# A change to a kernel

A Trainium2 kernel in raw Bass. Each change is traced through the code before it is run; then its result is given, and at the end why.

## The inputs

The reference program's inputs, by name, type and shape:

~~~text
L0_attn_x: float32 [1, 1024, 256]
L0_attn_w_qkv: float32 [256, 768]
L0_attn_w_out: float32 [256, 256]
L0_attn_decay_param: float32 [16]
L0_ffn_router_w: float32 [8, 256]
L0_ffn_w_gate_up: float32 [8, 256, 1024]
L0_ffn_w_down: float32 [8, 512, 256]
L0_ffn_shared_gate_up: float32 [256, 1024]
L0_ffn_shared_down: float32 [512, 256]
~~~

## The kernel

This version passes the check below.

~~~python
from contextlib import ExitStack
import concourse.bass as bass
from concourse import mybir
ALU = mybir.AluOpType
ACT = mybir.ActivationFunctionType
AX = mybir.AxisListType
F32 = mybir.dt.float32
F32R = mybir.dt.float32r
BF16 = mybir.dt.bfloat16
I32 = mybir.dt.int32
P = 128
HEADS = 16
EPS_LN = 1e-5
EPS_DEN = 1e-6
SLOTS = 144
HS = SLOTS // 2
WARM = 14
def build(nc, x, w_qkv, w_out, decay_param, router_w, w_gate_up, w_down, shared_gate_up, shared_down, out):
    _, T, D = x.shape
    E, _, F2 = w_gate_up.shape
    F = F2 // 2
    NT = T // P
    KC = D // P
    FC = F // P
    NH = T // 512
    TH = NT // NH
    HC = HEADS // KC
    HD = D // HEADS
    TILES = (T + E * (SLOTS - 1)) // SLOTS
    STEPS = (T - 1) // SLOTS
    ROWS = (TILES + 3) * SLOTS
    x_rows = x.rearrange("a (i p) d -> p (a i) d", p=P)
    out_rows = out.rearrange("a (i p) d -> p (a i) d", p=P)
    sorted_rows = nc.dram_tensor("sorted_rows", (ROWS, D), F32, kind="Internal").ap()
    rden_rows = nc.dram_tensor("rden_rows", (NT * D, P), F32, kind="Internal").ap()
    den_rows = nc.dram_tensor("den_rows", (NT * HEADS, P), F32, kind="Internal").ap()
    with ExitStack() as ctx:
        def sb(name, shape, dt):
            return ctx.enter_context(nc.sbuf_tensor(name, shape, dt))
        def sem(name):
            return ctx.enter_context(nc.semaphore(name))
        ident = sb("ident", [P, P], F32)
        before = sb("before", [P, P], BF16)
        ones = sb("ones", [P, P], BF16)
        nothing = sb("nothing", [P, P], BF16)
        eps = sb("eps", [P, 1], F32)
        root_eps = sb("root_eps", [P, 1], F32)
        head_of = sb("head_of", [P, KC, HEADS], F32)
        head_r = sb("head_r", [P, KC, HEADS], F32R)
        spread = sb("spread", [HEADS, KC, P], F32)
        em = sb("em", [P, E], F32)
        em_int = sb("em_int", [P, E], I32)
        steps_int = sb("steps_int", [P, E, STEPS + 1], I32)
        steps = sb("steps", [P, E, STEPS + 1], F32)
        restart = sb("restart", [P, E, NT], F32)
        ones8 = sb("ones8", [P, E], F32)
        ZK = 16
        ZW = ROWS * D // P // ZK
        zeros = sb("zeros", [P, ZW], F32)
        x_sb = sb("x_sb", [P, NT, D], F32)
        xn = sb("xn", [P, NT, D], F32)
        bn = sb("bn", [P, NT, 6], F32)
        mv = sb("mv", [P, NT, 2], F32)
        ve = sb("ve", [P, NT], F32)
        sd = sb("sd", [P, NT], F32)
        rs = sb("rs", [P, NT], F32)
        rt = sb("rt", [P, NT], F32)
        rstd = sb("rstd", [P, NT], F32)
        shift = sb("shift", [P, NT], F32)
        xT_hi = sb("xT_hi", [P, KC, T], F32R)
        xT_lo = sb("xT_lo", [P, KC, T], F32R)
        router = sb("router", [E, D], F32)
        rT = sb("rT", [P, KC, 2, E], F32R)
        logits = sb("logits", [P, E, NT], F32)
        top = sb("top", [P, NT], F32)
        is_top = sb("is_top", [P, E, NT], F32)
        cand = sb("cand", [P, E, NT], F32)
        first = sb("first", [P, NT], F32)
        chosen = sb("chosen", [P, E, NT], BF16)
        upto = sb("upto", [P, E, NT], F32)
        pos = sb("pos", [P, E, NT], F32)
        over = sb("over", [P, E, STEPS + 1], F32)
        tiles_of = sb("tiles_of", [P, E], F32)
        tiles_upto = sb("tiles_upto", [P, E], F32)
        base = sb("base", [P, E], F32)
        slot = sb("slot", [P, NT], F32)
        slot_row = sb("slot_row", [P, NT], I32)
        plan = sb("plan", [1, E], I32)
        gexp = sb("gexp", [P, NT], F32)
        gone = sb("gone", [P, NT], F32)
        gate = sb("gate", [P, NT], F32)
        wqkv = sb("wqkv", [P, KC, 3 * D], F32)
        wqkv_hi = sb("wqkv_hi", [P, KC, 3 * D], F32R)
        wqkv_lo = sb("wqkv_lo", [P, KC, 3 * D], F32R)
        wout = sb("wout", [P, KC, D], F32)
        dec_h = sb("dec_h", [HEADS, 1], F32)
        dec_in = sb("dec_in", [HEADS, 1], F32)
        dec_e = sb("dec_e", [HEADS, 1], F32)
        dec_1 = sb("dec_1", [HEADS, 1], F32)
        decay = sb("decay", [P, KC], F32)
        ez = sb("ez", [P, 2, 512], F32)
        rz = sb("rz", [P, 2, 512], F32)
        q_sb = sb("q_sb", [P, KC, T], F32)
        ksum = sb("ksum", [P, KC, T], F32)
        kvsum = sb("kvsum", [P, KC, T], F32)
        den = sb("den", [NT * HEADS, P], F32)
        rden = sb("rden", [NT * HEADS, P], F32)
        att_hi = sb("att_hi", [P, KC, T], F32R)
        att_lo = sb("att_lo", [P, KC, T], F32R)
        sgu = sb("sgu", [P, KC, F2], F32)
        sgu_hi = sb("sgu_hi", [P, KC, F2], F32R)
        sgu_lo = sb("sgu_lo", [P, KC, F2], F32R)
        sdn = sb("sdn", [P, FC, D], F32)
        hT_hi = [sb(f"hT_hi{n}", [P, FC, 512], F32R) for n in range(NH)]
        hT_lo = [sb(f"hT_lo{n}", [P, FC, 512], F32R) for n in range(NH)]
        gu = [sb(f"gu{p}", [P, KC, F2], F32) for p in range(2)]
        dn = [sb(f"dn{p}", [P, FC, D], F32) for p in range(2)]
        xgT = sb("xgT", [P, KC, SLOTS], F32)
        yT = sb("yT", [P, KC, SLOTS], F32)
        yrow = sb("yrow", [HS, 2, D], F32)
        early = wqkv[:, :, :].rearrange("p c n -> p (c n)")
        xg = early[0:HS, 0:2 * D].rearrange("p (j d) -> p j d", j=2)
        hr = early[:, 2 * D:2 * D + FC * SLOTS].rearrange("p (f s) -> p f s", f=FC)
        lrow = early[0:2 * E, 0:T].rearrange("p (n t) -> p n t", n=NH)
        second_hi = wqkv_hi[:, :, :].rearrange("p c n -> p (c n)")
        second_lo = wqkv_lo[:, :, :].rearrange("p c n -> p (c n)")
        sdn_hi = second_hi[:, 0:FC * D].rearrange("p (f d) -> p f d", f=FC)
        sdn_lo = second_lo[:, 0:FC * D].rearrange("p (f d) -> p f d", f=FC)
        wout_hi = second_hi[:, FC * D:(FC + KC) * D].rearrange("p (c d) -> p c d", c=KC)
        wout_lo = second_lo[:, FC * D:(FC + KC) * D].rearrange("p (c d) -> p c d", c=KC)
        h_sb = sgu[:, 0, :].rearrange("p (b t) -> p b t", b=2)
        den_h = sgu[0:HEADS, 1, :]
        qk_hi, qk_lo = att_hi, att_lo
        act_sb = rz
        silu_early = early[:, 2 * D:].rearrange("p (b t) -> p b t", b=2)
        def silu_of(k):
            return (act_sb if k == LAST else silu_early)[:, k % 2, :]
        rspread = ksum
        y_tok = q_sb[:, :, :].rearrange("p c (j d) -> p (c j) d", d=D)
        ps = ctx.enter_context(nc.psum_tensor("ps", [P, 8, 512], F32))
        ROUTE = 6
        logit_ps = ps[:, 7, 0:NT * 2 * E].rearrange("p (i h e) -> p e i h", h=2, e=E)
        rank_ps = ps[:, ROUTE, 128:128 + NT * E]
        count_ps = ps[:, ROUTE, 192:192 + NT * E]
        s_x = [sem(f"s_x{n}") for n in range(2 * NH)]
        s_router = sem("s_router")
        s_dec = sem("s_dec")
        s_decp = sem("s_decp")
        s_wk = sem("s_wk")
        s_wv = sem("s_wv")
        s_wq = sem("s_wq")
        s_wout = sem("s_wout")
        s_sgu = sem("s_sgu")
        s_sdn = sem("s_sdn")
        s_gu = [sem(f"s_gu{p}") for p in range(2)]
        s_dn = [sem(f"s_dn{p}") for p in range(2)]
        s_zero = sem("s_zero")
        s_const = sem("s_const")
        s_var = sem("s_var")
        s_sd = sem("s_sd")
        s_rstd = sem("s_rstd")
        s_xn = sem("s_xn")
        s_xna = sem("s_xna")
        s_xT = sem("s_xT")
        s_rT = sem("s_rT")
        s_rhi = sem("s_rhi")
        s_rlo = sem("s_rlo")
        s_xhi = sem("s_xhi")
        s_xlo = sem("s_xlo")
        s_lrow = sem("s_lrow")
        s_lcopy = sem("s_lcopy")
        s_logit = sem("s_logit")
        s_top = sem("s_top")
        s_gexp = sem("s_gexp")
        s_chosen = sem("s_chosen")
        s_rank = sem("s_rank")
        s_slot = sem("s_slot")
        s_plan = sem("s_plan")
        s_xs = sem("s_xs")
        s_scatter = sem("s_scatter")
        s_whk = sem("s_whk")
        s_whq = sem("s_whq")
        s_whv = sem("s_whv")
        s_wlk = sem("s_wlk")
        s_wlv = sem("s_wlv")
        s_wlq = sem("s_wlq")
        s_dece = sem("s_dece")
        s_dech = sem("s_dech")
        s_decay = sem("s_decay")
        s_relu = sem("s_relu")
        s_qkv = sem("s_qkv")
        s_er = sem("s_er")
        s_k = sem("s_k")
        s_kv = sem("s_kv")
        s_ks = sem("s_ks")
        s_kvs = sem("s_kvs")
        s_q = sem("s_q")
        s_qkv_sum = sem("s_qkv_sum")
        s_qk = sem("s_qk")
        s_qkh = sem("s_qkh")
        s_qkl = sem("s_qkl")
        s_den = sem("s_den")
        s_rden = sem("s_rden")
        s_denc = sem("s_denc")
        s_denst = sem("s_denst")
        s_denld = sem("s_denld")
        s_rdram = sem("s_rdram")
        s_spread = sem("s_spread")
        s_att = sem("s_att")
        s_atth = sem("s_atth")
        s_attl = sem("s_attl")
        s_shi = sem("s_shi")
        s_slo = sem("s_slo")
        s_phi = sem("s_phi")
        s_plo = sem("s_plo")
        s_sg = sem("s_sg")
        s_ss = sem("s_ss")
        s_sh = sem("s_sh")
        s_shh = sem("s_shh")
        s_shl = sem("s_shl")
        s_xg0 = sem("s_xg0")
        s_xg = sem("s_xg")
        s_xgT = sem("s_xgT")
        s_xgc = sem("s_xgc")
        s_gup = sem("s_gup")
        s_silu = sem("s_silu")
        s_hr = sem("s_hr")
        s_down = sem("s_down")
        s_yT = sem("s_yT")
        s_yback = sem("s_yback")
        s_yrow = sem("s_yrow")
        s_ystore = sem("s_ystore")
        s_stored = sem("s_stored")
        s_gather = [sem(f"s_gather{i}") for i in range(NT)]
        s_acc = sem("s_acc")
        s_sum = sem("s_sum")
        s_fin = sem("s_fin")
        s_out = sem("s_out")
        s_dve = sem("s_dve")
        block = ctx.enter_context(nc.Block())
        gu_dram = w_gate_up.rearrange("e (c p) n -> e p c n", p=P)
        dn_dram = w_down.rearrange("e (c p) n -> e p c n", p=P)
        LAST = NH * FC - 1
        gate_bank = [4, 0, 2, 4, 0, 2, 4, 2]
        den_bank = [7, 4]
        bank_user = {3: 0, 4: 1, 5: 2, 6: 3}
        def three(o, w_hi, w_lo, m_hi, m_lo, start, stop):
            nc.tensor.matmul(o, w_hi, m_hi, start=start, stop=False)
            nc.tensor.matmul(o, w_hi, m_lo, start=False, stop=False)
            return nc.tensor.matmul(o, w_lo, m_hi, start=False, stop=stop)
        @block.sync
        def _(sp):
            def x_load(n):
                two = slice(2 * n, 2 * n + 2)
                sp.dma_start(x_sb[:, two, :], x_rows[:, two, :]).then_inc(s_x[n], 16)
            def w_load(j, s_w):
                cols = slice(j * D, (j + 1) * D)
                sp.dma_start(wqkv[:, :, cols], w_qkv.rearrange("(c p) n -> p c n", p=P)[:, :, cols]).then_inc(s_w, 16)
            x_load(0)
            x_load(1)
            w_load(1, s_wk)
            sp.wait_ge(s_x[1], 16)
            w_load(2, s_wv)
            x_load(2)
            x_load(3)
            w_load(0, s_wq)
            sp.wait_ge(s_wq, 16)
            sp.dma_start(sgu[:, :, :], shared_gate_up.rearrange("(c p) n -> p c n", p=P)).then_inc(s_sgu, 16)
            sp.wait_ge(s_const, 1)
            sp.dma_start(sorted_rows.rearrange("r d -> (r d)").rearrange("(p k w) -> p k w", p=P, k=ZK),
                         zeros[:, :].unsqueeze(1).broadcast_to([P, ZK, ZW])).then_inc(s_zero, 16)
            sp.dma_start(sdn[:, :, :], shared_down.rearrange("(c p) n -> p c n", p=P)).then_inc(s_sdn, 16)
            sp.dma_start(wout[:, :, :], w_out.rearrange("(c p) n -> p c n", p=P)).then_inc(s_wout, 16)
            for e in range(2):
                sp.dma_start(gu[e][:, :, :], gu_dram[e]).then_inc(s_gu[e], 16)
                sp.dma_start(dn[e][:, :, :], dn_dram[e]).then_inc(s_dn[e], 16)
            ends = []
            def sorted_load(t):
                sp.dma_start(xg, sorted_rows[bass.ds(t * SLOTS + SLOTS, SLOTS), :].rearrange("(j p) d -> p j d", p=HS)).then_inc(s_xg, 16)
            def rows_of(e):
                ends.append(sp.value_load(plan[0:1, e:e + 1], min_val=e + 1, max_val=TILES))
                with sp.Fori(ends[e - 1] if e else 0, ends[e]) as t:
                    sp.wait_ge(s_xgT, t + 2)
                    sorted_load(t + 2)
            def refill(e):
                p = e % 2
                rows_of(e)
                done = ends[e]
                sp.wait_ge(s_gup, 2 * done)
                sp.dma_start(gu[p][:, :, :], gu_dram[e + 2]).then_inc(s_gu[p], 16)
                sp.wait_ge(s_down, done)
                sp.dma_start(dn[p][:, :, :], dn_dram[e + 2]).then_inc(s_dn[p], 16)
            sp.wait_ge(s_scatter, 16 * NT)
            sp.wait_ge(s_wlk, 1)
            sp.wait_ge(s_wlv, 1)
            sp.wait_ge(s_wlq, 1)
            sp.dma_start(xg, sorted_rows[SLOTS:2 * SLOTS, :].rearrange("(j p) d -> p j d", p=HS)).then_inc(s_xg0, 16)
            sp.wait_ge(s_plan, 1)
            sp.wait_ge(s_xgT, 1)
            sp.dma_start(xg, sorted_rows[2 * SLOTS:3 * SLOTS, :].rearrange("(j p) d -> p j d", p=HS)).then_inc(s_xg, 16)
            for e in range(4):
                refill(e)
            sp.wait_ge(s_rdram, 16)
            for c in range(KC):
                sp.dma_start(rspread[:, c, :].rearrange("p (i t) -> p i t", i=NT),
                             rden_rows.rearrange("(i c p) t -> c p i t", c=KC, p=P)[c]).then_inc(s_spread, 16)
            for e in range(4, E - 2):
                refill(e)
            for e in range(E - 2, E):
                rows_of(e)
            sp.wait_ge(s_xg, 16 * ends[7] + 16)
            for i in range(NT):
                sp.wait_ge(s_fin, i + 1)
                sp.dma_start(out_rows[:, i, :], x_sb[:, i, :]).then_inc(s_out, 16)
            sp.wait_ge(s_out, 16 * NT)
        @block.gpsimd
        def _(pool):
            pool.memset(eps[:, :], EPS_LN)
            pool.memset(zeros[:, :], 0.0).then_inc(s_const, 1)
            pool.memset(ident[:, :], 0.0).then_inc(s_const, 1)
            pool.memset(ones[:, :], 1.0).then_inc(s_const, 1)
            pool.memset(nothing[:, :], 0.0)
            pool.memset(head_of[:, :, :], 1.0).then_inc(s_const, 1)
            pool.memset(spread[:, :, :], 1.0).then_inc(s_const, 1)
            pool.wait_ge(s_const, 5)
            pool.affine_select(out=ident[:, :], in_=ident[:, :], compare_op=ALU.not_equal, fill=1.0,
                               base=0, pattern=[[-1, P]], channel_multiplier=1).then_inc(s_const, 1)
            pool.affine_select(out=before[:, :], in_=nothing[:, :], compare_op=ALU.is_gt, fill=-1.0,
                               base=0, pattern=[[1, P]], channel_multiplier=-1).then_inc(s_const, 1)
            pool.affine_select(out=head_of[:, :, :], in_=head_of[:, :, :], compare_op=ALU.is_ge, fill=0.0,
                               base=0, pattern=[[P, KC], [-HD, HEADS]], channel_multiplier=1).then_inc(s_const, 1)
            pool.affine_select(out=spread[:, :, :], in_=spread[:, :, :], compare_op=ALU.is_ge, fill=0.0,
                               base=0, pattern=[[P, KC], [1, P]], channel_multiplier=-HD).then_inc(s_const, 1)
            pool.wait_ge(s_const, 9)
            pool.affine_select(out=head_of[:, :, :], in_=head_of[:, :, :], compare_op=ALU.is_ge, fill=0.0,
                               base=HD - 1, pattern=[[-P, KC], [HD, HEADS]], channel_multiplier=-1).then_inc(s_const, 1)
            pool.affine_select(out=spread[:, :, :], in_=spread[:, :, :], compare_op=ALU.is_ge, fill=0.0,
                               base=HD - 1, pattern=[[-P, KC], [-1, P]], channel_multiplier=HD).then_inc(s_const, 1)
            pool.iota(em_int[:, :], pattern=[[1, E]], base=-E, channel_multiplier=0).then_inc(s_const, 1)
            pool.iota(steps_int[:, :, :], pattern=[[0, E], [SLOTS, STEPS + 1]], base=0,
                      channel_multiplier=0).then_inc(s_const, 1)
            pool.memset(restart[:, :, :], 1.0).then_inc(s_const, 1)
            pool.memset(ones8[:, :], 1.0).then_inc(s_const, 1)
            pool.memset(yT[:, :, :], 0.0).then_inc(s_yT, 1)
            pool.memset(yrow[:, :, :], 0.0).then_inc(s_yrow, 1)
            pool.wait_ge(s_const, 15)
            pool.memset(restart[:, :, 0:1], 0.0).then_inc(s_const, 1)
            pool.tensor_copy(em[:, :], em_int[:, :]).then_inc(s_const, 1)
            pool.tensor_copy(steps[:, :, 1:], steps_int[:, :, 1:]).then_inc(s_const, 1)
            pool.memset(steps[:, :, 0:1], -1.0).then_inc(s_const, 1)
            pool.tensor_copy(head_r[:, :, :], head_of[:, :, :]).then_inc(s_const, 1)
            pool.wait_ge(s_whq, 1)
            pool.tensor_tensor(wqkv_lo[:, :, 0:D], wqkv[:, :, 0:D], wqkv_hi[:, :, 0:D].bitcast(F32), ALU.subtract).then_inc(s_wlq, 1)
            pool.wait_ge(s_zero, 16)
            pool.wait_ge(s_yrow, 1)
            pool.dma_start(sorted_rows[0:SLOTS, :].rearrange("(j p) d -> p j d", p=HS), yrow[:, :, :]).then_inc(s_ystore, 16)
            pool.wait_ge(s_slot, 1)
            for i in range(NT):
                pool.wait_ge(s_xs, i + 1)
                pool.indirect_dma_start(sorted_rows, bass.IndirectOffsetOnAxis(ap=slot_row[:, i:i + 1], axis=0),
                                        xn[:, i, :], None).then_inc(s_scatter, 16)
            pool.wait_ge(s_plan, 1)
            total = pool.value_load(plan[0:1, E - 1:E], min_val=E, max_val=TILES)
            with pool.Fori(0, total) as t:
                pool.wait_ge(s_yrow, t + 2)
                pool.dma_start(sorted_rows[bass.ds(t * SLOTS, SLOTS), :].rearrange("(j p) d -> p j d", p=HS), yrow[:, :, :]).then_inc(s_ystore, 16)
            pool.wait_ge(s_yrow, total + 2)
            pool.dma_start(sorted_rows[bass.ds(total * SLOTS, SLOTS), :].rearrange("(j p) d -> p j d", p=HS), yrow[:, :, :]).then_inc(s_ystore, 16)
            pool.wait_ge(s_qkv_sum, KC)
            pool.wait_ge(s_ystore, 16 * total + 32)
            pool.sem_inc(s_stored, 1)
            pool.wait_ge(s_stored, 1)
            for i in range(NT):
                pool.indirect_dma_start(y_tok[:, i, :], None, sorted_rows,
                                        bass.IndirectOffsetOnAxis(ap=slot_row[:, i:i + 1], axis=0)).then_inc(s_gather[i], 16)
            for i in range(NT):
                pool.wait_ge(s_gather[i], 16)
        @block.scalar
        def _(act):
            A = nc.scalar.activation
            def norm(n):
                act.wait_ge(s_rstd, n + 1)
                for i in range(n * TH + (3, 2)[n], (n + 1) * TH):
                    A(xn[:, i, :], x_sb[:, i, :], ACT.Identity, scale=rstd[:, i:i + 1], bias=shift[:, i:i + 1]).then_inc(s_xna, 1)
            def x_hi(n):
                act.wait_ge(s_xT, TH * (n + 1))
                for c in range(KC):
                    A(xT_hi[:, c, n * 512:(n + 1) * 512], ps[:, 4 + c, :], ACT.Copy).then_inc(s_xhi, 1)
            act.dma_start(router[:, :], router_w).then_inc(s_router, 16)
            act.dma_start(dec_in[:, :], decay_param.rearrange("(h o) -> h o", o=1)).then_inc(s_dec, 16)
            act.wait_ge(s_const, 1)
            A(root_eps[:, :], eps[:, :], ACT.Sqrt)
            act.wait_ge(s_var, 1)
            A(sd[:, 0:TH], mv[:, 0:TH, 1], ACT.Sqrt, bias=eps[:, 0:1]).then_inc(s_sd, 1)
            act.wait_ge(s_wk, 16)
            A(wqkv_hi[:, :, D:2 * D], wqkv[:, :, D:2 * D], ACT.Copy).then_inc(s_whk, 1)
            norm(0)
            act.wait_ge(s_rT, 1)
            A(rT[:, :, 0, :], ps[:, 7, 0:KC * E].rearrange("p (c e) -> p c e", e=E), ACT.Copy).then_inc(s_rhi, 1)
            x_hi(0)
            act.wait_ge(s_wv, 16)
            A(wqkv_hi[:, :, 2 * D:3 * D], wqkv[:, :, 2 * D:3 * D], ACT.Copy).then_inc(s_whv, 1)
            act.wait_ge(s_wq, 16)
            A(wqkv_hi[:, :, 0:D], wqkv[:, :, 0:D], ACT.Copy).then_inc(s_whq, 1)
            act.wait_ge(s_var, 2)
            A(sd[:, TH:NT], mv[:, TH:NT, 1], ACT.Sqrt, bias=eps[:, 0:1]).then_inc(s_sd, 1)
            norm(1)
            act.wait_ge(s_dec, 16)
            A(dec_e[:, :], dec_in[:, :], ACT.Exp, scale=-1.0).then_inc(s_dece, 1)
            x_hi(1)
            def scale_tokens(tiles):
                act.wait_ge(s_xT, NT)
                act.wait_ge(s_slot, 1)
                for i in tiles:
                    A(xn[:, i, :], xn[:, i, :], ACT.Identity, scale=gate[:, i:i + 1]).then_inc(s_xs, 1)
            for a in range(2 * NH):
                for j, t in ((0, 3 * a), (1, 3 * a + 2)):
                    act.wait_ge(s_qkv, t + 1)
                    if a >= 1:
                        act.wait_ge((s_k, s_q)[j], a)
                    A(rz[:, j, :], ps[:, t % 4, :], ACT.Relu, scale=-1.0).then_inc(s_relu, 1)
                    act.wait_ge(s_relu, 2 * a + j + 1)
                    A(ez[:, j, :], rz[:, j, :], ACT.Exp, scale=-1.0).then_inc(s_er, 1)
                    if t == 2:
                        act.wait_ge(s_wlk, 1)
                        act.wait_ge(s_wlv, 1)
                        act.wait_ge(s_wlq, 1)
                        act.wait_ge(s_lrow, NH)
                        A(lrow[:, 1, :], ps[0:2 * E, ROUTE, :], ACT.Copy).then_inc(s_lcopy, 1)
                    if t in (2, 5):
                        c = t // 3
                        act.wait_ge(s_sgu, 16)
                        A(sgu_hi[:, c, :], sgu[:, c, :], ACT.Copy).then_inc(s_shi, 1)
                    if t == 5:
                        act.wait_ge(s_top, 1)
                        A(gexp[:, :], top[:, :], ACT.Exp, scale=-1.0).then_inc(s_gexp, 1)
                    if t in (8, 9):
                        scale_tokens({8: range(0, 3), 9: range(3, NT)}[t])
            def sorted_copy(done, bank):
                act.wait_ge(s_xgT, done)
                A(xgT[:, :, :], ps[:, bank, 0:KC * SLOTS].rearrange("p (c s) -> p c s", c=KC), ACT.Copy).then_inc(s_xgc, 1)
            def hidden_hi(k):
                act.wait_ge(s_sh, k + 1)
                A(hT_hi[k // FC][:, k % FC, :], h_sb[:, k % 2, :], ACT.Copy).then_inc(s_shh, 1)
            ends = []
            def read_end(e):
                ends.append(act.value_load(plan[0:1, e:e + 1], min_val=e + 1, max_val=TILES))
            def gate_silu(k):
                act.wait_ge(s_sg, 2 * k + 1)
                if k >= 2:
                    act.wait_ge(s_sh, k - 1)
                A(silu_of(k), ps[:, gate_bank[k], :], ACT.Silu).then_inc(s_ss, 1)
            act.wait_ge(s_plan, 1)
            for k in range(LAST):
                gate_silu(k)
                if k < 6:
                    read_end((0, 1, 2, 3, 6, 7)[k])
                if k == FC - 1:
                    act.wait_ge(s_sdn, 16)
                    A(sdn_hi, sdn[:, :, :], ACT.Copy).then_inc(s_phi, 1)
                if k == FC:
                    act.wait_ge(s_wout, 16)
                    A(wout_hi, wout[:, :, :], ACT.Copy).then_inc(s_phi, 1)
                if k == LAST - 1:
                    sorted_copy(1, 7)
                if k >= 1:
                    hidden_hi(k - 1)
            hidden_hi(LAST - 1)
            one_, two, three_, four, seven, total = ends
            def expert_tiles(begin, end):
                with act.Fori(begin, end) as t:
                    for h in range(2):
                        act.wait_ge(s_gup, 2 * t + (h + 1))
                        A(act_sb[:, h, 0:2 * SLOTS], ps[:, 2 * h, 0:2 * SLOTS], ACT.Silu).then_inc(s_silu, 1)
                    sorted_copy(t + 2, 4)
                    act.wait_ge(s_down, t + 1)
                    A(yT[:, :, :], ps[:, 5:7, 0:SLOTS], ACT.Copy).then_inc(s_yT, 1)
            def qk_high(n):
                act.wait_ge(s_qk, NH * KC)
                for c in range(KC):
                    A(qk_hi[:, c, n * 512:(n + 1) * 512], ksum[:, c, n * 512:(n + 1) * 512], ACT.Copy).then_inc(s_qkh, 1)
            def den_copy(n):
                act.wait_ge(s_den, n + 1)
                A(den_h[:, n * 512:(n + 1) * 512], ps[0:HEADS, den_bank[n], :], ACT.Copy).then_inc(s_denc, 1)
            expert_tiles(0, one_)
            qk_high(0)
            qk_high(1)
            expert_tiles(one_, two)
            den_copy(0)
            den_copy(1)
            act.wait_ge(s_denc, NH)
            act.dma_start(den_rows.rearrange("(i h) t -> h i t", h=HEADS), den_h.rearrange("h (i t) -> h i t", t=P)).then_inc(s_denst, 16)
            expert_tiles(two, three_)
            act.wait_ge(s_denst, 16)
            act.dma_start(den[:, :], den_rows).then_inc(s_denld, 16)
            expert_tiles(three_, four)
            act.wait_ge(s_rden, 1)
            act.dma_start(rden_rows.rearrange("(q d) t -> q d t", d=HD), rden[:, :].unsqueeze(1).broadcast_to([NT * HEADS, HD, P])).then_inc(s_rdram, 16)
            expert_tiles(four, seven)
            for c in range(KC):
                act.wait_ge(s_att, c + 1)
                A(att_hi[:, c, :], kvsum[:, c, :], ACT.Copy).then_inc(s_atth, 1)
            expert_tiles(seven, total)
            gate_silu(LAST)
            hidden_hi(LAST)
        @block.vector
        def _(dve):
            steps_done = [0]
            def mark(ins):
                steps_done[0] += 1
                ins.then_inc(s_dve, 1)
                return steps_done[0]
            def need(step):
                dve.wait_ge(s_dve, step)
            def link(ins):
                need(mark(ins))
            V = nc.vector
            def statistics(i):
                if i % 2 == 0:
                    dve.wait_ge(s_x[i // 2], 16)
                return V.bn_stats(bn[:, i, :], x_sb[:, i, :])
            def variances(n):
                for i in range(n * TH, (n + 1) * TH):
                    ins = V.bn_aggr(mv[:, i, :], bn[:, i, :])
                ins.then_inc(s_var, 1)
                dve.wait_ge(s_var, n + 1)
                h = slice(n * TH, (n + 1) * TH)
                V.tensor_scalar(ve[:, h], mv[:, h, 1], EPS_LN, None, ALU.add)
            def normalise(n):
                h = slice(n * TH, (n + 1) * TH)
                dve.wait_ge(s_sd, n + 1)
                link(V.reciprocal(rs[:, h], sd[:, h]))
                link(V.scalar_tensor_tensor(rt[:, h], rs[:, h], -0.5, rs[:, h], ALU.mult, ALU.mult))
                link(V.tensor_tensor(rt[:, h], rt[:, h], ve[:, h], ALU.mult))
                link(V.scalar_tensor_tensor(rstd[:, h], rt[:, h], 1.5, rs[:, h], ALU.add, ALU.mult))
                V.scalar_tensor_tensor(shift[:, h], mv[:, h, 0], -1.0, rstd[:, h], ALU.mult, ALU.mult).then_inc(s_rstd, 1)
                for i in range(n * TH, n * TH + (3, 2)[n]):
                    V.tensor_scalar(xn[:, i, :], x_sb[:, i, :], mv[:, i, 0:1], rstd[:, i:i + 1], ALU.subtract, ALU.mult).then_inc(s_xn, 1)
            def x_lo(n):
                cols = slice(n * 512, (n + 1) * 512)
                for c in range(KC):
                    dve.wait_ge(s_xhi, 2 * n + c + 1)
                    V.tensor_tensor(xT_lo[:, c, cols], ps[:, 4 + c, :], xT_hi[:, c, cols].bitcast(F32), ALU.subtract).then_inc(s_xlo, 1)
            def w_lo(j):
                cols = slice(j * D, (j + 1) * D)
                return V.tensor_tensor(wqkv_lo[:, :, cols], wqkv[:, :, cols], wqkv_hi[:, :, cols].bitcast(F32), ALU.subtract)
            em_b = em[:, :].unsqueeze(2).broadcast_to([P, E, NT])
            flat = "p e i -> p (e i)"
            def choose():
                dve.wait_ge(s_logit, 1)
                link(V.tensor_reduce(logits[:, :, :], logit_ps, AX.X, ALU.add))
                V.tensor_reduce(top[:, :], logits[:, :, :].rearrange("p e i -> p i e"), AX.X, ALU.max).then_inc(s_top, 1)
                dve.wait_ge(s_top, 1)
                link(V.tensor_tensor(is_top[:, :, :], logits[:, :, :], top[:, :].unsqueeze(1).broadcast_to([P, E, NT]), ALU.is_equal))
                dve.wait_ge(s_const, 19)
                link(V.tensor_tensor(cand[:, :, :], is_top[:, :, :], em_b, ALU.mult))
                link(V.tensor_reduce(first[:, :], cand[:, :, :].rearrange("p e i -> p i e"), AX.X, ALU.min))
                V.tensor_tensor(chosen[:, :, :], em_b, first[:, :].unsqueeze(1).broadcast_to([P, E, NT]), ALU.is_equal).then_inc(s_chosen, 1)
            def place():
                dve.wait_ge(s_rank, 1)
                up = mark(V.tensor_tensor_scan(upto[:, :, :].rearrange(flat), restart[:, :, :].rearrange(flat), count_ps, 0.0, ALU.mult, ALU.add))
                dve.wait_ge(s_gexp, 1)
                one = mark(V.tensor_scalar(gone[:, :], gexp[:, :], 1.0, None, ALU.add))
                need(up)
                more = mark(V.tensor_tensor(over[:, :, :], upto[:, :, NT - 1:NT].broadcast_to([P, E, STEPS + 1]), steps[:, :, :], ALU.is_gt))
                at = mark(V.tensor_tensor(pos[:, :, :].rearrange(flat), upto[:, :, :].rearrange(flat), rank_ps, ALU.add))
                need(more)
                own = mark(V.tensor_reduce(tiles_of[:, :], over[:, :, :], AX.X, ALU.add))
                need(one)
                V.reciprocal(gate[:, :], gone[:, :])
                need(own)
                link(V.tensor_tensor_scan(tiles_upto[:, :], ones8[:, :], tiles_of[:, :], 0.0, ALU.mult, ALU.add))
                link(V.tensor_tensor(base[:, :], tiles_upto[:, :], tiles_of[:, :], ALU.subtract))
                need(at)
                link(V.scalar_tensor_tensor(pos[:, :, :], base[:, :].unsqueeze(2).broadcast_to([P, E, NT]), float(SLOTS), pos[:, :, :], ALU.mult, ALU.add))
                link(V.tensor_tensor(pos[:, :, :], pos[:, :, :], chosen[:, :, :], ALU.mult))
                link(V.tensor_reduce(slot[:, :], pos[:, :, :].rearrange("p e i -> p i e"), AX.X, ALU.add))
                V.tensor_scalar(slot_row[:, :], slot[:, :], float(SLOTS), None, ALU.add).then_inc(s_slot, 1)
                V.tensor_copy(plan[:, :], tiles_upto[0:1, :]).then_inc(s_plan, 1)
            for i in range(TH):
                ins = statistics(i)
            link(ins)
            variances(0)
            normalise(0)
            dve.wait_ge(s_whk, 1)
            w_lo(1).then_inc(s_wlk, 1)
            for i in range(TH, TH + 2):
                statistics(i)
            x_lo(0)
            dve.wait_ge(s_rhi, 1)
            V.tensor_tensor(rT[:, :, 1, :], ps[:, 7, 0:KC * E].rearrange("p (c e) -> p c e", e=E),
                            rT[:, :, 0, :].bitcast(F32), ALU.subtract).then_inc(s_rlo, 1)
            dve.wait_ge(s_whv, 1)
            w_lo(2).then_inc(s_wlv, 1)
            for i in range(TH + 2, NT):
                ins = statistics(i)
            link(ins)
            variances(1)
            normalise(1)
            dve.wait_ge(s_dece, 1)
            link(V.tensor_scalar(dec_1[:, :], dec_e[:, :], 1.0, None, ALU.add))
            V.reciprocal(dec_h[:, :], dec_1[:, :]).then_inc(s_dech, 1)
            dve.wait_ge(s_wlk, 1)
            dve.wait_ge(s_wlv, 1)
            dve.wait_ge(s_wlq, 1)
            dve.wait_ge(s_lrow, 1)
            V.tensor_copy(lrow[:, 0, :], ps[0:2 * E, ROUTE, :]).then_inc(s_lcopy, 1)
            x_lo(1)
            def half(a):
                return a % 2, slice(a // 2 * 512, (a // 2 + 1) * 512)
            for a in range(2 * NH):
                c, cols = half(a)
                dve.wait_ge(s_er, 2 * a + 1)
                V.scalar_tensor_tensor(ksum[:, c, cols], ps[:, (3 * a) % 4, :], 1.0, ez[:, 0, :], ALU.add, ALU.max).then_inc(s_k, 1)
                dve.wait_ge(s_qkv, 3 * a + 2)
                dve.wait_ge(s_k, a + 1)
                V.tensor_tensor(kvsum[:, c, cols], ksum[:, c, cols], ps[:, (3 * a + 1) % 4, :], ALU.mult).then_inc(s_kv, 1)
                dve.wait_ge(s_er, 2 * a + 2)
                V.scalar_tensor_tensor(q_sb[:, c, cols], ps[:, (3 * a + 2) % 4, :], 1.0, ez[:, 1, :], ALU.add, ALU.max).then_inc(s_q, 1)
                if a == 0:
                    choose()
                if a == 1:
                    place()
                if a == KC:
                    for h in range(KC):
                        dve.wait_ge(s_shi, h + 1)
                        V.tensor_tensor(sgu_lo[:, h, :], sgu[:, h, :], sgu_hi[:, h, :].bitcast(F32), ALU.subtract).then_inc(s_slo, 1)
                    dve.wait_ge(s_decp, 1)
                    V.tensor_copy(decay[:, :], ps[:, 7, 256:256 + KC]).then_inc(s_decay, 1)
            def k_scan(a):
                c, cols = half(a)
                dve.wait_ge(s_kv, a + 1)
                dve.wait_ge(s_decay, 1)
                if a >= KC:
                    dve.wait_ge(s_ks, a - KC + 1)
                V.tensor_tensor_scan(ksum[:, c, cols], decay[:, c:c + 1].broadcast_to([P, 512]), ksum[:, c, cols],
                                     ksum[:, c, cols.start - 1:cols.start] if a >= KC else 0.0, ALU.mult, ALU.add).then_inc(s_ks, 1)
            def kv_scan(a):
                c, cols = half(a)
                dve.wait_ge(s_kv, a + 1)
                if a >= KC:
                    dve.wait_ge(s_kvs, a - KC + 1)
                V.tensor_tensor_scan(kvsum[:, c, cols], decay[:, c:c + 1].broadcast_to([P, 512]), kvsum[:, c, cols],
                                     kvsum[:, c, cols.start - 1:cols.start] if a >= KC else 0.0, ALU.mult, ALU.add).then_inc(s_kvs, 1)
            def q_ksum(a):
                c, cols = half(a)
                dve.wait_ge(s_ks, 2 * NH)
                dve.wait_ge(s_q, a + 1)
                V.tensor_tensor(ksum[:, c, cols], q_sb[:, c, cols], ksum[:, c, cols], ALU.mult).then_inc(s_qk, 1)
            def hidden_lo(k):
                dve.wait_ge(s_shh, k + 1)
                V.tensor_tensor(hT_lo[k // FC][:, k % FC, :], h_sb[:, k % 2, :], hT_hi[k // FC][:, k % FC, :].bitcast(F32), ALU.subtract).then_inc(s_shl, 1)
            ends = []
            def read_end(e):
                ends.append(dve.value_load(plan[0:1, e:e + 1], min_val=e + 1, max_val=TILES))
            def hidden(k):
                dve.wait_ge(s_ss, k + 1)
                dve.wait_ge(s_sg, 2 * k + 2)
                if k >= 2:
                    dve.wait_ge(s_shl, k - 1)
                V.tensor_tensor(h_sb[:, k % 2, :], silu_of(k), ps[:, gate_bank[k] + 1, :], ALU.mult).then_inc(s_sh, 1)
            dve.wait_ge(s_slo, KC)
            dve.wait_ge(s_plan, 1)
            for k in range(LAST):
                hidden(k)
                read_end((0, 1, 2, 3, 4, 6, 7)[k])
                if k < 2 * NH:
                    k_scan(k)
                elif k < 2 * NH + 2:
                    q_ksum(2 * (k - 2 * NH))
                    q_ksum(2 * (k - 2 * NH) + 1)
                if k >= 1:
                    hidden_lo(k - 1)
            hidden_lo(LAST - 1)
            def rows_copy(t):
                dve.wait_ge(s_yback, t + 1)
                dve.wait_ge(s_ystore, 16 * t + 16)
                V.tensor_copy(yrow[:, :, :].rearrange("p j d -> p (j d)"), ps[0:HS, 7, :]).then_inc(s_yrow, 1)
            one_, two, three_, four, five, seven, total = ends
            def expert_tiles(begin, end):
                with dve.Fori(begin, end) as t:
                    for h in range(2):
                        dve.wait_ge(s_silu, 2 * t + (h + 1))
                        V.tensor_tensor(hr[:, 2 * h:2 * h + 2, :].rearrange("p f s -> p (f s)"), act_sb[:, h, 0:2 * SLOTS],
                                        ps[:, 2 * h + 1, 0:2 * SLOTS], ALU.mult).then_inc(s_hr, 1)
                        if h == 0:
                            rows_copy(t)
            def qk_low(n):
                cols = slice(n * 512, (n + 1) * 512)
                for c in range(KC):
                    dve.wait_ge(s_qkh, n * KC + c + 1)
                    V.tensor_tensor(qk_lo[:, c, cols], ksum[:, c, cols], qk_hi[:, c, cols].bitcast(F32), ALU.subtract).then_inc(s_qkl, 1)
            expert_tiles(0, one_)
            kv_scan(0)
            kv_scan(1)
            expert_tiles(one_, two)
            qk_low(0)
            qk_low(1)
            expert_tiles(two, three_)
            kv_scan(2)
            kv_scan(3)
            expert_tiles(three_, four)
            dve.wait_ge(s_denld, 16)
            link(V.tensor_scalar(den[:, :], den[:, :], EPS_DEN, None, ALU.max))
            V.reciprocal(rden[:, :], den[:, :]).then_inc(s_rden, 1)
            dve.wait_ge(s_phi, 2)
            V.tensor_tensor(sdn_lo, sdn[:, :, :], sdn_hi.bitcast(F32), ALU.subtract).then_inc(s_plo, 1)
            expert_tiles(four, five)
            for c in range(KC):
                dve.wait_ge(s_kvs, 2 * NH)
                V.tensor_tensor(kvsum[:, c, :], q_sb[:, c, :], kvsum[:, c, :], ALU.mult).then_inc(s_qkv_sum, 1)
            V.tensor_tensor(wout_lo, wout[:, :, :], wout_hi.bitcast(F32), ALU.subtract).then_inc(s_plo, 1)
            expert_tiles(five, seven)
            dve.wait_ge(s_spread, 16 * KC)
            dve.wait_ge(s_qkv_sum, KC)
            for c in range(KC):
                V.tensor_tensor(kvsum[:, c, :], kvsum[:, c, :], rspread[:, c, :], ALU.mult).then_inc(s_att, 1)
            expert_tiles(seven, total)
            for c in range(KC):
                dve.wait_ge(s_atth, c + 1)
                V.tensor_tensor(att_lo[:, c, :], kvsum[:, c, :], att_hi[:, c, :].bitcast(F32), ALU.subtract).then_inc(s_attl, 1)
            rows_copy(total)
            hidden(LAST)
            hidden_lo(LAST)
            for i in range(NT):
                dve.wait_ge(s_gather[i], 16)
                V.tensor_tensor(x_sb[:, i, :], x_sb[:, i, :], y_tok[:, i, :], ALU.add).then_inc(s_sum, 1)
                dve.wait_ge(s_acc, i + 1)
                dve.wait_ge(s_sum, i + 1)
                V.tensor_tensor(x_sb[:, i, :], x_sb[:, i, :], ps[:, i, 0:D], ALU.add).then_inc(s_fin, 1)
        @block.tensor
        def _(pe):
            mm = nc.tensor.matmul
            tr = nc.tensor.transpose
            def transpose_tokens(n):
                for j in ((0, 3, 1, 2), (0, 1, 2, 3))[n]:
                    i = n * TH + j
                    if j < (3, 2)[n]:
                        pe.wait_ge(s_xn, 3 * n + j + 1)
                    else:
                        pe.wait_ge(s_xna, (1, j)[n])
                    if n and j == 0:
                        pe.wait_ge(s_xlo, 2)
                    for c in range(KC):
                        ins = tr(ps[:, 4 + c, j * P:(j + 1) * P], xn[:, i, c * P:(c + 1) * P], ident[:, :])
                    ins.then_inc(s_xT, 1)
            def router_logits(n):
                pe.wait_ge(s_rlo, 1)
                pe.wait_ge(s_xlo, 2 * n + 2)
                if n:
                    pe.wait_ge(s_lcopy, 1)
                cols = slice(n * 512, (n + 1) * 512)
                both = ps[0:2 * E, ROUTE, :]
                mm(both, rT[:, 0, :, :].rearrange("p h e -> p (h e)"), xT_hi[:, 0, cols], start=True, stop=False)
                for c in range(KC):
                    mm(both[0:E, :], rT[:, c, 0, :], xT_lo[:, c, cols], start=False, stop=False, skip_group_check=True)
                mm(both, rT[:, 1, :, :].rearrange("p h e -> p (h e)"), xT_hi[:, 1, cols], start=False, stop=True).then_inc(s_lrow, 1)
            def transpose_logits():
                pe.wait_ge(s_lcopy, NH)
                for i in range(NT):
                    n, j = i // TH, i % TH
                    ins = tr(ps[:, 7, i * 2 * E:(i + 1) * 2 * E], lrow[:, n, j * P:(j + 1) * P], ident[0:2 * E, 0:2 * E])
                ins.then_inc(s_logit, 1)
            def ranks():
                pe.wait_ge(s_chosen, 1)
                pick = chosen[:, :, :].rearrange("p e i -> p (e i)")
                mm(rank_ps, before[:, :], pick, start=True, stop=True)
                mm(count_ps, ones[:, :], pick, start=True, stop=True).then_inc(s_rank, 1)
            def qkv_tile(t):
                a, j = t // 3, (1, 2, 0)[t % 3]
                n, c = a // 2, a % 2
                if t == 0:
                    pe.wait_ge(s_whk, 1)
                elif t < 3:
                    pe.wait_ge((s_whv, s_whq)[t - 1], 1)
                if t:
                    pe.wait_ge(s_xlo, 2 * n + 2)
                if t >= 4:
                    u = t - 4
                    pe.wait_ge((s_k, s_kv, s_q)[u % 3], u // 3 + 1)
                rows = slice(n * 512, (n + 1) * 512)
                cols = slice(j * D + c * P, j * D + (c + 1) * P)
                o = ps[:, t % 4, :]
                def hi_hi():
                    for kc in range(KC):
                        if t == 0:
                            pe.wait_ge(s_xhi, kc + 1)
                        mm(o, wqkv_hi[:, kc, cols], xT_hi[:, kc, rows], start=(kc == 0), stop=False)
                def hi_lo(last):
                    for kc in range(KC):
                        if t == 0:
                            pe.wait_ge(s_xlo, kc + 1)
                        ins = mm(o, wqkv_hi[:, kc, cols], xT_lo[:, kc, rows], start=False, stop=last and kc == KC - 1)
                    return ins
                def lo_hi(last):
                    if t < 3:
                        pe.wait_ge((s_wlk, s_wlv, s_wlq)[t], 1)
                    for kc in range(KC):
                        ins = mm(o, wqkv_lo[:, kc, cols], xT_hi[:, kc, rows], start=False, stop=last and kc == KC - 1)
                    return ins
                hi_hi()
                if t == 0:
                    lo_hi(False)
                    ins = hi_lo(True)
                else:
                    hi_lo(False)
                    ins = lo_hi(True)
                ins.then_inc(s_qkv, 1)
            def shared_tile(k, u):
                n, f = k // FC, k % FC
                if k == 1:
                    pe.wait_ge((s_q, s_k)[u], (3, 4)[u])
                if k == 2:
                    pe.wait_ge((s_kv, s_q)[u], 4)
                if k in bank_user:
                    pe.wait_ge((s_ss, s_sh)[u], bank_user[k] + 1)
                for kc in range(KC):
                    if k == 0:
                        pe.wait_ge(s_slo, kc + 1)
                    if (k, u, kc) == (LAST - 1, 1, 1):
                        transpose_sorted(7, s_xg0, 16)
                    col = u * F + f * P
                    ins = three(ps[:, gate_bank[k] + u, :], sgu_hi[:, kc, col:col + P], sgu_lo[:, kc, col:col + P],
                                xT_hi[:, kc, n * 512:(n + 1) * 512], xT_lo[:, kc, n * 512:(n + 1) * 512], kc == 0, kc == KC - 1)
                ins.then_inc(s_sg, 1)
            def denominators(n, end):
                cols = slice(n * 512, (n + 1) * 512)
                pe.wait_ge((s_yrow, s_xgc)[n], end + 1)
                pe.wait_ge(s_qkl, KC * (n + 1))
                o = ps[0:HEADS, den_bank[n], :]
                for c in range(KC):
                    mm(o, head_r[:, c, :], qk_hi[:, c, cols], start=(c == 0), stop=False)
                    ins = mm(o, head_r[:, c, :], qk_lo[:, c, cols], start=False, stop=(c == KC - 1))
                ins.then_inc(s_den, 1)
            def transpose_sorted(bank, s_load, loaded):
                pe.wait_ge(s_load, loaded)
                for c in range(KC):
                    for j in range(2):
                        col = c * SLOTS + j * HS
                        ins = tr(ps[:, bank, col:col + HS], xg[:, j, c * P:(c + 1) * P], ident[0:HS, 0:HS])
                ins.then_inc(s_xgT, 1)
            def transpose_back(copied):
                pe.wait_ge(s_yT, copied)
                for c in range(KC):
                    for j in range(2):
                        ins = tr(ps[0:HS, 7, j * D + c * P:j * D + (c + 1) * P], yT[:, c, j * HS:(j + 1) * HS], ident[:, :])
                ins.then_inc(s_yback, 1)
            pe.wait_ge(s_const, 3)
            with pe.Fori(0, WARM) as _i:
                mm(ps[:, 0, :], ones[:, :], ones[:, :].unsqueeze(1).broadcast_to([P, 4, P]), start=True, stop=True)
            pe.wait_ge(s_const, 11)
            pe.wait_ge(s_router, 16)
            for c in range(KC):
                ins = tr(ps[:, 7, c * E:(c + 1) * E], router[:, c * P:(c + 1) * P], ident[0:E, 0:E])
            ins.then_inc(s_rT, 1)
            transpose_tokens(0)
            for t in range(3):
                qkv_tile(t)
            router_logits(0)
            transpose_tokens(1)
            qkv_tile(3)
            router_logits(1)
            qkv_tile(4)
            transpose_logits()
            qkv_tile(5)
            qkv_tile(6)
            ranks()
            pe.wait_ge(s_dech, 1)
            for c in range(KC):
                ins = mm(ps[:, 7, 256 + c:257 + c], spread[:, c, :], dec_h[:, :], start=True, stop=True)
            ins.then_inc(s_decp, 1)
            for t in range(7, 12):
                qkv_tile(t)
            ends = []
            def read_end():
                e = len(ends)
                ends.append(pe.value_load(plan[0:1, e:e + 1], min_val=e + 1, max_val=TILES))
            pe.wait_ge(s_plan, 1)
            for k in range(LAST):
                for u in range(2):
                    shared_tile(k, u)
                    if len(ends) < E:
                        read_end()
            pe.wait_ge(s_sh, LAST - 1)
            for e in range(E):
                p = e % 2
                pe.wait_ge(s_gu[p], 16 * (e // 2) + 16)
                with pe.Fori(ends[e - 1] if e else 0, ends[e]) as t:
                    pe.wait_ge(s_xgc, t + 1)
                    for h in range(2):
                        for u in range(2):
                            for f in (2 * h, 2 * h + 1):
                                for kc in range(KC):
                                    col = u * F + f * P
                                    ins = mm(ps[:, 2 * h + u, (f % 2) * SLOTS:(f % 2 + 1) * SLOTS],
                                             gu[p][:, kc, col:col + P], xgT[:, kc, :], start=(kc == 0), stop=(kc == KC - 1))
                        ins.then_inc(s_gup, 1)
                        if h == 0:
                            pe.wait_ge(s_yrow, t + 1)
                            if e == 2:
                                pe.wait_ge(s_denc, NH)
                            transpose_back(t + 1)
                    if e == 0:
                        pe.wait_ge(s_sh, LAST)
                    transpose_sorted(4, s_xg, 16 * t + 16)
                    pe.wait_ge(s_dn[p], 16 * (e // 2) + 16)
                    for h in range(2):
                        pe.wait_ge(s_hr, 2 * t + (h + 1))
                        for c in range(KC):
                            for f in (2 * h, 2 * h + 1):
                                ins = mm(ps[:, 5 + c, 0:SLOTS], dn[p][:, f, c * P:(c + 1) * P], hr[:, f, :],
                                         start=(f == 0), stop=(f == FC - 1))
                    ins.then_inc(s_down, 1)
                if e == 1:
                    for n in range(NH):
                        denominators(n, ends[e])
            total = ends[E - 1]
            def shared_down(i, fs):
                n, rows = i // TH, slice(i % TH * P, (i % TH + 1) * P)
                for f in fs:
                    three(ps[:, i, 0:D], hT_hi[n][:, f, rows], hT_lo[n][:, f, rows], sdn_hi[:, f, :], sdn_lo[:, f, :], f == 0, False)
            def attention_out(i):
                rows = slice(i * P, (i + 1) * P)
                for c in range(KC):
                    ins = three(ps[:, i, 0:D], att_hi[:, c, rows], att_lo[:, c, rows], wout_hi[:, c, :], wout_lo[:, c, :], False, c == KC - 1)
                ins.then_inc(s_acc, 1)
            shared_tile(LAST, 0)
            pe.wait_ge(s_yrow, total + 1)
            transpose_back(total + 1)
            shared_tile(LAST, 1)
            pe.wait_ge(s_shl, LAST)
            pe.wait_ge(s_plo, 1)
            for i in range(NT):
                if i == 2:
                    pe.wait_ge(s_sh, NH * FC)
                if i == 4:
                    pe.wait_ge(s_shl, NH * FC)
                    pe.wait_ge(s_xgc, total + 1)
                if i == 7:
                    pe.wait_ge(s_yrow, total + 2)
                shared_down(i, range(FC))
            pe.wait_ge(s_plo, 2)
            pe.wait_ge(s_attl, KC)
            for i in range(NT):
                attention_out(i)
_INS = ['L0_attn_x', 'L0_attn_w_qkv', 'L0_attn_w_out', 'L0_attn_decay_param', 'L0_ffn_router_w', 'L0_ffn_w_gate_up',
        'L0_ffn_w_down', 'L0_ffn_shared_gate_up', 'L0_ffn_shared_down']
_OUTS = [((1, 1024, 256), 'float32')]
def kernel(**inputs):
    import numpy as _np
    import concourse.bacc as _bacc
    from concourse import mybir as _mybir
    from concourse.bass_utils import run_bass_kernel_spmd as _run
    nc = _bacc.Bacc("TRN2", target_bir_lowering=False, num_devices=1)
    arrays, args = {}, []
    for name in _INS:
        a = _np.ascontiguousarray(inputs[name])
        arrays[f"in_{name}_dram"] = a
        args.append(nc.dram_tensor(f"in_{name}_dram", a.shape, _mybir.dt.from_np(a.dtype), kind="ExternalInput").ap())
    for i, (shape, dtype) in enumerate(_OUTS):
        dt = _mybir.dt.from_np(_np.dtype(dtype))
        args.append(nc.dram_tensor(f"out_{i}_dram", shape, dt, kind="ExternalOutput").ap())
    build(nc, *args)
    r = _run(nc, [arrays], core_ids=[0])
    return r.results[0]["out_0_dram"]
~~~

## The check

Each version is built for the chip and then run in the instruction-level simulator with its race detector on. The run must end, and the outputs must be finite and agree with the reference within bounds. A version can fail by a data race, a semaphore race, a deadlock, NaN or inf, wrong values, a read of memory that it has not written, or a refusal by the build. The simulator fills memory that was never written with NaN and refuses most reads of bytes that still belong to an earlier tile.

## Change 1, to the kernel above

~~~diff
--- before.py
+++ after.py
@@ -349,8 +349,6 @@
             pool.tensor_copy(steps[:, :, 1:], steps_int[:, :, 1:]).then_inc(s_const, 1)
             pool.memset(steps[:, :, 0:1], -1.0).then_inc(s_const, 1)
             pool.tensor_copy(head_r[:, :, :], head_of[:, :, :]).then_inc(s_const, 1)
-            pool.wait_ge(s_whq, 1)
-            pool.tensor_tensor(wqkv_lo[:, :, 0:D], wqkv[:, :, 0:D], wqkv_hi[:, :, 0:D].bitcast(F32), ALU.subtract).then_inc(s_wlq, 1)
             pool.wait_ge(s_zero, 16)
             pool.wait_ge(s_yrow, 1)
             pool.dma_start(sorted_rows[0:SLOTS, :].rearrange("(j p) d -> p j d", p=HS), yrow[:, :, :]).then_inc(s_ystore, 16)
@@ -552,7 +550,7 @@
                 V.tensor_reduce(top[:, :], logits[:, :, :].rearrange("p e i -> p i e"), AX.X, ALU.max).then_inc(s_top, 1)
                 dve.wait_ge(s_top, 1)
                 link(V.tensor_tensor(is_top[:, :, :], logits[:, :, :], top[:, :].unsqueeze(1).broadcast_to([P, E, NT]), ALU.is_equal))
-                dve.wait_ge(s_const, 19)
+                dve.wait_ge(s_const, 20)
                 link(V.tensor_tensor(cand[:, :, :], is_top[:, :, :], em_b, ALU.mult))
                 link(V.tensor_reduce(first[:, :], cand[:, :, :].rearrange("p e i -> p i e"), AX.X, ALU.min))
                 V.tensor_tensor(chosen[:, :, :], em_b, first[:, :].unsqueeze(1).broadcast_to([P, E, NT]), ALU.is_equal).then_inc(s_chosen, 1)
@@ -592,6 +590,8 @@
                             rT[:, :, 0, :].bitcast(F32), ALU.subtract).then_inc(s_rlo, 1)
             dve.wait_ge(s_whv, 1)
             w_lo(2).then_inc(s_wlv, 1)
+            dve.wait_ge(s_whq, 1)
+            w_lo(0).then_inc(s_wlq, 1)
             for i in range(TH + 2, NT):
                 ins = statistics(i)
             link(ins)
~~~

### Trace

1. Hunks in order.
 - Pool block: `pool.wait_ge(s_whq, 1)` and the Pool subtract that wrote `wqkv_lo[:, :, 0:D]` and incremented `s_wlq` go.
 - `choose()`: the wait on `s_const` rises from 19 to 20.
 - Vector block: after `w_lo(2).then_inc(s_wlv, 1)` come `dve.wait_ge(s_whq, 1)` and `w_lo(0).then_inc(s_wlq, 1)`.

2. Can `s_const` reach 20? Zeros, ident, ones, head_of and spread give 5. Four `affine_select` give 9, two more give 11. Two iotas, `restart` and `ones8` give 15. The `restart` column, `em`, `steps` copy, `steps` memset and `head_r` give 16, 17, 18, 19, 20. The total is exactly 20. The last Pool wait among these is `pool.wait_ge(s_const, 15)`, met by Pool's own work, so the new threshold depends on no other engine.

3. Is the new operand legal? `w_lo(0)` takes `cols = slice(0, D)`, which is `wqkv_lo[:, :, 0:256]`, with `wqkv[:, :, 0:256]` and the F32 bitcast of `wqkv_hi` as inputs. It matches the removed slice and shape [128, 2, 256]. All operands are in SBUF and start at partition 0, so both SBUF inputs start in one quadrant. Vector computes fp32 subtraction, so the low part has the same value.

4. Are its inputs ready? ACT waits `s_wq` for 16, then writes `wqkv_hi[:, :, 0:D]` with `.then_inc(s_whq, 1)`. The new `dve.wait_ge(s_whq, 1)` covers that write and, through ACT's wait, the DMA into `wqkv`. The Trainium skill's DMA page says the full 16 means all data landed.

5. Does moving the wait into Vector close a cycle? For `s_whq`, ACT must pass `norm(0)` (needs `s_rstd` 1), `s_rT`, `x_hi(0)` (needs `s_xT` 4), `s_wv` and `s_wq`. `s_rstd` 1 and three `s_xn` come from `normalise(0)`, earlier on Vector. The fourth tile comes from `norm(0)` itself. PE's router transpose needs `s_const` 11 and `s_router`. SP issues `w_load(0, s_wq)` after waiting only on `s_x[1]`. None needs Vector work behind the new wait. ACT asks for `s_var` 2 only after `s_whq`, so the later `variances(1)` blocks nothing here.

6. PE during the stall: `qkv_tile(0)` needs `s_xhi`, `s_wlk`, `s_xlo` 2; tile 1 needs `s_whv`, `s_wlv`; tile 2 needs `s_whq`, `s_wlq`. All Vector increments come before or at the new instruction. `router_logits(0)` needs `s_rlo`, earlier still. Then `transpose_tokens(1)` needs `normalise(1)`, which Vector reaches once `s_whq` arrives. No cycle.

7. Who reuses these bytes? `lrow`, `xg`, `hr` and `silu_early` alias `wqkv`. Vector's and ACT's `lrow` copies both wait `s_wlq` 1, as does SP before loading `xg`. `sdn_lo` and `wout_lo` alias `wqkv_lo`; Vector writes them late, after the shared tiles have followed all twelve qkv tiles on PE. `s_wlq` still has one increment and every wait asks for 1, so only one increment can meet it.

8. What did the removed Pool increment cover besides `wqkv_lo`? It stood behind `head_r`, the `yT` memset and the `yrow` memset. PE reads `head_r` in `denominators`, with no direct `s_const` 20 wait. Is that read now unordered? `choose()` waits 20 and then produces `chosen` with `s_chosen`; PE waits `s_chosen` in `ranks()`, long before `denominators`. The increment on the `head_r` copy is counted in the 20, so that chain closes it. A threshold of 19 would have left it out.

9. `yT`: `transpose_back(1)` waits `s_yT` 1, met only by Pool's memset, because ACT's first write of `yT` needs `s_down`, later in that PE trip. `yrow`: Pool waits `s_yrow` 1 before its first DMA, and `rows_copy(0)` waits `s_ystore` 16 and `s_yback` 1. Both have their own links. `em`, `steps`, `restart` and `ones8` are read by Vector after the wait for 20.

10. Pool neighbours after removal: next is `pool.wait_ge(s_zero, 16)`, which orders the zero fill before the row DMA. Scatters wait `s_slot` and `s_xs`; gathers wait `s_qkv_sum` and `s_stored`. None leaned on `s_whq`. Vector neighbours: the two statistics calls write `bn`, untouched by `w_lo(0)`, and `link(ins)` still follows them.

11. Weighing: no fault survives. The riskiest access is PE's read of `head_r`, closed by `dve.wait_ge(s_const, 20)` leading to `s_chosen`. The second is the early Vector stall on `s_whq`, closed by ACT's order. The forecast is a pass.

Verdict before the run: it passes the check (chance of passing: 95 in 100).

### Result

The version passed the check. It also gave the right result on a Trainium2 chip.

## Why change 1 passed

A near version failed with a data race:

~~~text
RaceCondition: Single-core race (core 0)
READ(head_r) without proper synchronization with prior op WRITE(head_r) which is Pool instruction #29, but this READ is only synchronized with Pool instructions through #28.
Prior Instruction I-395 :  PL TensorCopy out=[dt.float32r@head_r_set:[[32, 128], [1, 32]]] in=[dt.float32@head_of_set:[[32, 128], [1, 32]]]  update:S[s_const]++1
Current Instruction I-1896 :  PE Matmult wait:S[s_qkl]>=2 out=[dt.float32@ps_set+3584:[[4096, 16], [1, 512]]] in=[dt.float32r@att_hi_set:[[2048, 128], [1, 512]], dt.float32r@head_r_set:[[32, 128], [1, 16]]] start_tensor_calc=True stop_tensor_calc=False tile_size=(128, 32) tile_position=(0, 0) 
~~~

From that version to this one:

~~~diff
--- before.py
+++ after.py
@@ -551,5 +551,5 @@
                 dve.wait_ge(s_top, 1)
                 link(V.tensor_tensor(is_top[:, :, :], logits[:, :, :], top[:, :].unsqueeze(1).broadcast_to([P, E, NT]), ALU.is_equal))
-                dve.wait_ge(s_const, 19)
+                dve.wait_ge(s_const, 20)
                 link(V.tensor_tensor(cand[:, :, :], is_top[:, :, :], em_b, ALU.mult))
                 link(V.tensor_reduce(first[:, :], cand[:, :, :].rearrange("p e i -> p i e"), AX.X, ALU.min))
~~~

The weak place is PE's read of `head_r` in `denominators`, which waits on `s_yrow` or `s_xgc` and on `s_qkl`, with no `s_const` wait of its own covering the copy. In the earlier kernel Pool's `s_wlq` increment came after the `head_r` copy, and PE's wait on `s_wlq` in `qkv_tile(2)` ordered the read. After the change `s_wlq` comes from Vector, so that wait no longer says anything about the copy.

The `head_r` copy is the 20th `s_const` increment. `dve.wait_ge(s_const, 20)` therefore waits for it. Vector then increments `s_chosen`, and PE's `pe.wait_ge(s_chosen, 1)` in `ranks()` stands long before `denominators`.

The near version differs only in the threshold 19, which stops at the `steps[:, :, 0:1]` memset. Its message names `WRITE(head_r)` as Pool #29, says PE is synchronized only through #28, and shows the reader waiting on `s_qkl` >= 2: the first denominator matmul. The rule that a read must be ordered after the write comes from the message; the counts come from the code.

The moved subtraction adds no cycle: ACT's path to `s_whq` needs only Vector work that stands before the new wait.

The trace in hindsight. The forecast was right. Step 8 decided it: it named `head_r`, traced `s_const` 20 through `s_chosen` to PE, and said 19 would leave the copy out, which the near version's message confirms. Step 2's count of 20 holds on recount. The pass also settles step 5's question about a deadlock through `s_whq`, and the good chip result agrees. What the near version's race would do on a chip is not run. No step rested on a left-out line.

To carry over. When an instruction with a semaphore increment moves to another engine, list the earlier writes on the old engine that its increment also covered, and for each reader recount the increments up to the wait that must now cover them.
